# A change to a kernel

A Trainium2 kernel in Tile for eight cores. Each change is traced through the code before it is run; then its result is given, and at the end why.

## The inputs

From the reference program:

~~~python
kernel_name = 'mk_recurrent_d1_jaxref_r8_e9e358'
_drawn_inputs = setup_float32
def setup_float32(seed: int=0):
    np.random.seed(seed)
    _w = jnp.asarray
    def _L0_attn_setup():
        import jax, jax.numpy as jnp
        import numpy as np
        D_MODEL = 128
        NUM_HEADS = 16
        HEAD_DIM = D_MODEL // NUM_HEADS
        WINDOW = 128
        SCALE = HEAD_DIM ** (-0.5)
        key = jax.random.key(0)
        ks = jax.random.split(key, 5)
        B, S = (2, 256)
        x = jax.random.normal(ks[0], (B, S, D_MODEL), dtype=jnp.float32)
        init = lambda k: jax.random.normal(k, (D_MODEL, D_MODEL), dtype=jnp.float32) * D_MODEL ** (-0.5)
        return {'x': x, 'Wq': init(ks[1]), 'Wk': init(ks[2]), 'Wv': init(ks[3]), 'Wo': init(ks[4])}
    _L0_attn_in = _L0_attn_setup()
    def _L0_ffn_setup():
        import jax, jax.numpy as jnp
        import numpy as np
        E, D, F = (8, 128, 512)
        B, S = (4, 256)
        def _layernorm(x, g, b, eps=1e-05):
            mu = jnp.mean(x, axis=-1, keepdims=True)
            var = jnp.var(x, axis=-1, keepdims=True)
            return (x - mu) * jax.lax.rsqrt(var + eps) * g + b
        key = jax.random.key(0)
        ks = jax.random.split(key, 5)
        return {'input_features': jax.random.normal(ks[0], (B, S, D), jnp.float32), 'centroids': jax.random.normal(ks[1], (E, D), jnp.float32) * 0.1, 'ln_g': jnp.ones((E, D), jnp.float32), 'ln_b': jnp.zeros((E, D), jnp.float32), 'w1': jax.random.normal(ks[2], (E, F, D), jnp.float32) * (1.0 / np.sqrt(D).astype(np.float32)), 'b1': jnp.zeros((E, F), jnp.float32), 'w2': jax.random.normal(ks[3], (E, D, F), jnp.float32) * (1.0 / np.sqrt(F).astype(np.float32)), 'b2': jnp.zeros((E, D), jnp.float32)}
    _L0_ffn_in = _L0_ffn_setup()
    _d = {'L0_attn_x': _L0_attn_in['x'], 'L0_attn_Wq': _L0_attn_in['Wq'], 'L0_attn_Wk': _L0_attn_in['Wk'], 'L0_attn_Wv': _L0_attn_in['Wv'], 'L0_attn_Wo': _L0_attn_in['Wo'], 'L0_ffn_centroids': _L0_ffn_in['centroids'], 'L0_ffn_ln_g': _L0_ffn_in['ln_g'], 'L0_ffn_ln_b': _L0_ffn_in['ln_b'], 'L0_ffn_w1': _L0_ffn_in['w1'], 'L0_ffn_b1': _L0_ffn_in['b1'], 'L0_ffn_w2': _L0_ffn_in['w2'], 'L0_ffn_b2': _L0_ffn_in['b2']}
    _x0 = _d['L0_attn_x']
    _d['L0_attn_x'] = jax.random.normal(jax.random.fold_in(jax.random.key(0), 1), (4, 512, 128), dtype=_x0.dtype)
    del _x0
    return _d
def setup_float32(seed=0):
    import zlib
    import numpy as np
    out = dict(_drawn_inputs(seed))
    spreads = {'L0_ffn_ln_g': (1.0, 0.6),
     'L0_ffn_ln_b': (0.0, 0.8),
     'L0_ffn_b1': (0.0, 0.8),
     'L0_ffn_b2': (0.0, 0.8)}
    factors = {}
    for name, (base, spread) in spreads.items():
        noise = np.random.default_rng([zlib.crc32(name.encode()), seed]).standard_normal(out[name].shape)
        drawn = base * np.exp(spread * noise) if base else spread * noise
        out[name] = jnp.asarray(drawn.astype(out[name].dtype))
    for name, factor in factors.items():
        out[name] = (out[name] * factor).astype(out[name].dtype)
    return out
def setup_inputs():
    return {k: jnp.asarray(v).astype(jnp.bfloat16) for k, v in setup_float32(0).items()}
~~~

## The kernel

This version passes the check below.

~~~python
import numpy as np
import ml_dtypes
import concourse.bass as bass
from concourse import mybir
from concourse.libnrt import PhysicalAddress, logical_to_physical_core_id
from concourse.replica_groups import get_dma_mask_from_physical
from concourse.kernels.custom_comms.mesh import tile_mesh_allgather_device
BF = mybir.dt.bfloat16
F32 = mybir.dt.float32
U32 = mybir.dt.uint32
I32 = mybir.dt.int32
ALU = mybir.AluOpType
ACTF = mybir.ActivationFunctionType
AX = mybir.AxisListType
EPS = 1e-5
SCALE = 8.0 ** -0.5
BIG = 1e30
CAP = 64
SAFE = 64.0
GROUPS = [list(range(8))]
def input_shard_spec():
    all8 = ("core_a", "core_b", "hbm")
    return {
        "L0_attn_x": (("core_a", "core_b"), None, None),
        "L0_ffn_ln_g": (all8, None),
        "L0_ffn_ln_b": (all8, None),
        "L0_ffn_w1": (all8, None, None),
        "L0_ffn_b1": (all8, None),
        "L0_ffn_w2": (all8, None, None),
    }
def kernel(tc, ins, outs):
    nc = tc.nc
    x = ins["L0_attn_x"]
    out = outs[0]
    eye = np.eye(128, dtype=np.float32)
    k_np = np.zeros((128, 476), np.float32)
    k_np[:, 0:128] = eye
    k_np[:, 128:256] = eye[::-1]
    for p in range(128):
        k_np[p, 256 + (p // 8) % 4] = 1.0
    k_np[:, 260:268] = np.arange(8)
    k_np[:, 268:284] = np.tile(256 * np.arange(8), 2)
    k_np[:, 332:460] = np.triu(np.ones((128, 128)))
    for p in range(128):
        k_np[p, 460 + p // 8] = 1.0
    s_row = (256 * np.arange(8)[:, None] + np.arange(1, CAP + 1)[None, :]).reshape(1, 512)
    s_np = np.zeros((128, 644), np.float32)
    s_np[:, 0:512] = s_row
    s_np[:, 512:516] = s_row.reshape(4, 128).T
    s_np[:, 516:644] = eye
    c_s = nc.inline_tensor(s_np.astype(np.float16), name="c_slots")
    c_k = nc.inline_tensor(k_np.astype(ml_dtypes.bfloat16), name="c_const")
    nc.scalar.preload_act_table_set("natural_log_exp_and_others")
    with (
        tc.tile_pool(name="sb", bufs=1) as sb,
        tc.tile_pool(name="wp", bufs=10) as wkp,
        tc.tile_pool(name="wh", bufs=4) as wkh,
        tc.psum_pool(name="ps", bufs=1) as ps,
    ):
        def pair(tag, shape, dt, name):
            return ps.tile(shape, dt, name=name, tag=tag)
        def bank(tag, shape, dt, name):
            return ps.tile(shape, dt, name=name, tag=tag)
        x4 = sb.tile([128, 4, 128], BF, name="x4")
        nc.sync.dma_start(out=x4[:], in_=x[0].rearrange("(k p) d -> p k d", p=128))
        cid = sb.tile([128, 476], BF, name="cid")
        nc.scalar.dma_start(out=cid[:], in_=c_k[:, :])
        ident = cid[:, 0:128]
        base = cid[:, 268:284]
        tri = cid[:, 332:460]
        heads = cid[:, 460:476]
        wnat = sb.tile([128, 4, 128], BF, name="wnat")
        nc.sync.dma_start(out=wnat[:, 1, :], in_=ins["L0_attn_Wk"][:, :])
        nc.scalar.dma_start(out=wnat[:, 0, :], in_=ins["L0_attn_Wq"][:, :])
        w1n = sb.tile([128, 4, 128], BF, name="w1n")
        nc.sync.dma_start(out=w1n[:].rearrange("p c d -> p (c d)"), in_=ins["L0_ffn_w1"][0].rearrange("(p c) d -> p (c d)", c=4))
        w2n = sb.tile([128, 512], BF, name="w2n")
        nc.scalar.dma_start(out=w2n[:], in_=ins["L0_ffn_w2"][0])
        nc.sync.dma_start(out=wnat[:, 2, :], in_=ins["L0_attn_Wv"][:, :])
        nc.sync.dma_start(out=wnat[:, 3, :], in_=ins["L0_attn_Wo"][:, :])
        F16 = mybir.dt.float16
        kc = sb.tile([128, 644], F16, name="kc")
        nc.sync.dma_start(out=kc[:], in_=c_s[:, :])
        keys = kc[:, 0:512]
        gb = sb.tile([128, 2], BF, name="gb")
        nc.gpsimd.dma_start(out=gb[:, 0:1], in_=ins["L0_ffn_ln_g"][0].rearrange("(p o) -> p o", o=1))
        nc.gpsimd.dma_start(out=gb[:, 1:2], in_=ins["L0_ffn_ln_b"][0].rearrange("(p o) -> p o", o=1))
        b1r = sb.tile([128, 512], BF, name="b1r")
        nc.vector.memset(b1r[:], 0.0)
        nc.gpsimd.dma_start(out=b1r[0:1, :], in_=ins["L0_ffn_b1"][:, :])
        cent = sb.tile([128, 128], BF, name="cent")
        nc.vector.memset(cent[:], 0.0)
        nc.gpsimd.dma_start(out=cent[0:8, :], in_=ins["L0_ffn_centroids"][:, :])
        b2n = sb.tile([128, 128], BF, name="b2n")
        nc.vector.memset(b2n[:], 0.0)
        nc.gpsimd.dma_start(out=b2n[0:8, :], in_=ins["L0_ffn_b2"][:, :])
        E = mybir.EngineType
        order = tc.manual_schedule(engines={E.PE, E.Activation, E.DVE, E.Pool})
        order.__enter__()
        zeros = sb.tile([128, 512], BF, name="zeros")
        nc.vector.memset(zeros[:], 0.0)
        warm = bank("y", [128, 512], F32, "warm")
        for i in range(7):
            nc.tensor.matmul(warm[:], lhsT=zeros[:, 0:128], rhs=zeros[:], start=True, stop=True, skip_group_check=True)
        vh = nc.vector.partition_id() % 2
        sh = nc.sync.partition_id() % 2
        xe = sb.tile([128, 256], BF, name="xe")
        nc.sync.dma_start(out=xe[0:64, :], in_=x[0][bass.ds(sh * 384, 128), :].rearrange("(p t) d -> p (t d)", t=2))
        nc.sync.dma_start(out=xe[64:128, :], in_=x[0][bass.ds(sh * 128 + 128, 128), :].rearrange("(p t) d -> p (t d)", t=2))
        ones = sb.tile([128, 128], BF, name="ones")
        nc.vector.memset(ones[:], 1.0)
        on128 = sb.tile([128, 128], BF, name="on128")
        nc.vector.memset(on128[:], 1.0 / 128.0)
        vaug = sb.tile([128, 3, 16, 9], BF, name="vaug")
        nc.vector.memset(vaug[:, :, :, 8:9], 1.0)
        every = sb.tile([128, 7, 256], BF, name="every")
        nc.vector.memset(every[:], 0.0)
        xa = x4[:, bass.ds(vh * 3, 1), :].rearrange("p o d -> p (o d)")
        xb_ = x4[:, bass.ds(vh + 1, 1), :].rearrange("p o d -> p (o d)")
        xc = x4[:, bass.ds(2 - vh, 1), :].rearrange("p o d -> p (o d)")
        xs = [xa, xb_, xc]
        st = sb.tile([128, 3, 6], F32, name="st")
        mv = sb.tile([128, 3, 2], F32, name="mv")
        vv = sb.tile([128, 5], F32, name="vv")
        rr = sb.tile([128, 5], F32, name="rr")
        half = sb.tile([128, 1], F32, name="half")
        nc.vector.memset(half[:], -0.5)
        z = sb.tile([128, 3, 128], BF, name="z")
        zr = sb.tile([128, 384], BF, name="zr")
        zw = pair("c", [128, 1024], F32, "zw")
        zps = zw[:, 0:512].bitcast(BF)
        wf = zw[:, 512:1024]
        wt = sb.tile([128, 3, 128], BF, name="wt")
        aps = pair("b", [128, 2048], BF, "aps")
        cf = sb.tile([128, 12], F32, name="cf")
        ij = sb.tile([128, 128], BF, name="ij")
        kT = sb.tile([128, 384], BF, name="kT")
        qb = sb.tile([128, 256], BF, name="qb")
        qm = sb.tile([128, 4, 256], BF, name="qm")
        w1t = sb.tile([128, 512], BF, name="w1t")
        wsend1 = sb.tile([128, 512], BF, name="wsend1")
        wsend2 = sb.tile([128, 512], BF, name="wsend2")
        def normal(b, r):
            nc.vector.tensor_scalar(out=z[:, b, :], in0=xs[b], scalar1=mv[:, b, 0:1], scalar2=rr[:, r:r + 1], op0=ALU.subtract, op1=ALU.mult)
        gbf = sb.tile([128, 2], F32, name="gbf")
        nc.gpsimd.tensor_copy(gbf[:], gb[:])
        gn = sb.tile([128, 1], F32, name="gn")
        nc.gpsimd.tensor_scalar(out=gn[:], in0=gbf[:, 1:2], scalar1=gbf[:, 0:1], scalar2=1.0 / 128.0, op0=ALU.subtract, op1=ALU.mult)
        mone = sb.tile([128, 256], BF, name="mone")
        nc.gpsimd.affine_select(out=mone[:, 128:256], in_=ones[:], pattern=[[1, 128]], base=0, channel_multiplier=-1, compare_op=ALU.is_ge, fill=0.0)
        nc.gpsimd.affine_select(out=mone[:, 0:128], in_=ones[:], pattern=[[-1, 128]], base=0, channel_multiplier=1, compare_op=ALU.is_ge, fill=0.0)
        wgt = sb.tile([128, 2, 128], BF, name="wgt")
        nc.gpsimd.memset(wgt[:], 0.0)
        fold = sb.tile([128, 128], BF, name="fold")
        nc.gpsimd.tensor_scalar(out=fold[:], in0=ident, scalar1=gbf[:, 0:1], scalar2=gn[:], op0=ALU.mult, op1=ALU.add)
        for i in range(2):
            nc.tensor.transpose(aps[:, i * 128:(i + 1) * 128], wnat[:, i, :], ident)
        wps = pair("a", [128, 2048], BF, "wps")
        for c in range(4):
            nc.tensor.transpose(wps[:, c * 128:(c + 1) * 128], w1n[:, c, :], ident)
        for b in range(2):
            nc.vector.bn_stats(st[:, b, :], xs[b])
        for b in range(2):
            nc.vector.bn_aggr(mv[:, b, :], st[:, b, :])
        nc.vector.tensor_scalar_add(vv[:, 0:2], mv[:, 0:2, 1], EPS)
        nc.vector.tensor_scalar(out=vv[:, 2:4], in0=mv[:, 0:2, 1], scalar1=1.0 + EPS, scalar2=EPS + EPS * EPS, op0=ALU.mult, op1=ALU.add)
        nc.scalar.activation(rr[:, 0:4], vv[:, 0:4], ACTF.Ln)
        nc.scalar.activation(rr[:, 0:4], rr[:, 0:4], ACTF.Exp, scale=-0.5)
        nc.scalar.preload_act_table_set("exp_and_others")
        nc.vector.tensor_copy(ij[:], cid[:, bass.ds(vh * 128, 128)])
        nc.vector.tensor_copy(cf[:], cid[:, 256:268])
        normal(0, 0)
        normal(1, 1)
        for b in range(2):
            nc.tensor.transpose(zps[:, b * 128:(b + 1) * 128], z[:, b, :], ij[:])
        nc.vector.tensor_copy(wt[:, 0:2, :].rearrange("p a b -> p (a b)"), aps[:, 0:256])
        nc.vector.bn_stats(st[:, 2, :], xs[2])
        for b in range(2):
            nc.tensor.transpose(aps[:, 512 + b * 128:640 + b * 128], z[:, b, :], ident)
        nc.tensor.transpose(aps[:, 768:896], cent[:], ident)
        nc.tensor.transpose(aps[:, 256:384], wnat[:, 2, :], ident)
        w2v = w2n[:].rearrange("d (p c) -> d c p", c=4)
        nc.vector.tensor_copy(zr[:, 0:256], zps[:, 0:256])
        nc.vector.bn_aggr(mv[:, 2, :], st[:, 2, :])
        zn = sb.tile([128, 256], BF, name="zn")
        nc.vector.tensor_copy(zn[:], aps[:, 512:768])
        nc.vector.tensor_scalar_add(vv[:, 4:5], mv[:, 2, 1:2], EPS)
        nc.gpsimd.tensor_tensor(out=rr[:, 4:5], in0=vv[:, 4:5], in1=half[:], op=ALU.pow)
        rat = sb.tile([128, 2], F32, name="rat")
        nc.gpsimd.tensor_tensor(out=rat[:], in0=vv[:, 0:2], in1=rr[:, 0:2], op=ALU.mult)
        nc.gpsimd.tensor_tensor(out=rat[:], in0=rat[:], in1=rr[:, 2:4], op=ALU.mult)
        centT = sb.tile([128, 8], BF, name="centT")
        nc.vector.tensor_copy(centT[:], aps[:, 768:776])
        qps = bank("o", [128, 512], F32, "qps")
        kps = bank("y", [128, 512], F32, "kps")
        nc.tensor.matmul(qps[:, 0:256], lhsT=wt[:, 0, :], rhs=zr[:, 0:256], start=True, stop=True)
        nc.tensor.matmul(kps[:, 0:256], lhsT=wt[:, 1, :], rhs=zr[:, 0:256], start=True, stop=True)
        nc.scalar.copy(w1t[:], wps[:, 0:512])
        nc.vector.tensor_scalar(out=qm[:, 0, :], in0=qps[:, 0:256], scalar1=cf[:, 0:1], scalar2=None, op0=ALU.mult)
        nc.scalar.copy(kT[:, 0:256], kps[:, 0:256])
        nc.tensor.matmul(wf, lhsT=fold[:], rhs=w1t[:], start=True, stop=False)
        nc.tensor.matmul(wf.rearrange("d (c p) -> d c p", c=4), lhsT=on128[:], rhs=b1r[:].rearrange("o (p c) -> o c p", c=4), start=False, stop=True)
        nc.scalar.copy(wsend1[:], wf)
        nc.vector.tensor_copy(qb[:], qps[:, 0:256])
        normal(2, 4)
        wot = sb.tile([128, 128], BF, name="wot")
        sqk = sb.tile([128, 384], BF, name="sqk")
        sqq = sb.tile([128, 256], BF, name="sqq")
        def qmask(m):
            nc.vector.tensor_scalar(out=qm[:, m, :], in0=qb[:], scalar1=cf[:, m:m + 1], scalar2=None, op0=ALU.mult)
        def squares_k():
            nc.vector.tensor_tensor(out=sqk[:], in0=kT[:], in1=kT[:], op=ALU.mult)
        wall1 = sb.tile([128, 8, 512], BF, name="wall1")
        wall2 = sb.tile([128, 8, 512], BF, name="wall2")
        coll = tc.collective(replica_groups=GROUPS, shared_outs=[wall1[:], wall2[:]], sems=2)
        cw = coll.__enter__()
        def send1():
            return cw.remote_dma_broadcast_einops(wall1[:], wsend1[:], remote_sem=cw.sems[0], repeat="R p f -> S p R f")
        def send2(i1):
            i2 = cw.remote_dma_broadcast_einops(wall2[:], wsend2[:], remote_sem=cw.sems[1], repeat="R p f -> S p R f")
            cw.wait_inc(cw.sems[0], i1, acquire=[wall1[:]])
            cw.wait_inc(cw.sems[1], i2, acquire=[wall2[:]])
            coll.__exit__(None, None, None)
        opened = []
        def pv(P, gi, c0, kb, qb, h):
            nc.tensor.matmul(ops[:, qb * 144 + h * 9:qb * 144 + h * 9 + 9], lhsT=P[:, gi, c0:c0 + 128], rhs=vaug[:, kb, h, :],
                             start=not opened, stop=False, skip_group_check=True)
            opened.append(1)
        def keep_ge(ap, sign, n):
            nc.gpsimd.affine_select(out=ap, in_=ap, pattern=[[0, n], [-sign, 128]], base=0, channel_multiplier=sign,
                                    compare_op=ALU.is_ge, fill=0.0)
        def less_max(S, gi, c0, qb, h, nm):
            nc.tensor.matmul(S[:, gi, c0:c0 + 128], lhsT=nm[:, qb, h:h + 1].to_broadcast([128, 128]), rhs=ident, start=False, stop=True, skip_group_check=True)
        class Unit:
            def __init__(self, kind, gp, m=None):
                self.kind, self.gp, self.m = kind, gp, m
                self.heads = (lambda gi, mm: 4 * (2 * gp + gi) + mm)
            def mm(self, tag, nm=None):
                S = self.S = pair(tag, [128, 2, 512], F32, "S")
                gp, m = self.gp, self.m
                kw = dict(stop=(nm is None), skip_group_check=True)
                if self.kind == "ab":
                    for kb in range(2):
                        for gi in range(2):
                            r = slice(32 * (2 * gp + gi), 32 * (2 * gp + gi) + 32)
                            nc.tensor.matmul(S[:, gi, kb * 256:kb * 256 + 256], lhsT=kT[r, kb * 128:kb * 128 + 128], rhs=qm[r, m, :], start=True, **kw)
                            for qb_ in range(2 if nm is not None else 0):
                                less_max(S, gi, kb * 256 + qb_ * 128, qb_, self.heads(gi, m), nm)
                else:
                    for m in range(4):
                        for gi in range(2):
                            r = slice(32 * (2 * gp + gi), 32 * (2 * gp + gi) + 32)
                            nc.tensor.matmul(S[:, gi, m * 128:m * 128 + 128], lhsT=kT[r, 256:384], rhs=qm[r, m, 128:256], start=True, **kw)
                            if nm is not None:
                                less_max(S, gi, m * 128, 1, self.heads(gi, m), nm)
            def exp(self):
                self.P = wkp.tile([128, 2, 512], BF, name="P")
                nc.scalar.activation(self.P[:], self.S[:], ACTF.Exp, scale=SCALE)
            def mask(self, dve=False):
                P = self.P
                if dve:
                    nc.vector.tensor_tensor(out=P[:, :, 128:384], in0=P[:, :, 128:384], in1=mone[:].unsqueeze(1).to_broadcast([128, 2, 256]), op=ALU.mult)
                    return
                if self.kind == "ab":
                    keep_ge(P[:, :, 128:256], 1, 2)
                    keep_ge(P[:, :, 256:384], -1, 2)
                else:
                    keep_ge(P[:].rearrange("p g (m q) -> p (g m) q", m=4), -1, 8)
            def pv(self):
                P = self.P
                for gi in range(2):
                    if self.kind == "ab":
                        h = self.heads(gi, self.m)
                        pv(P, gi, 0, 0, 0, h)
                        pv(P, gi, 384, 1, 1, h)
                        pv(P, gi, 128, 0, 1, h)
                        pv(P, gi, 256, 1, 0, h)
                    else:
                        for m in range(4):
                            pv(P, gi, m * 128, 2, 1, self.heads(gi, m))
            def all(self, tag, nm):
                self.mm(tag, nm)
                self.exp()
                self.mask()
                self.pv()
        bad = sb.tile([128, 4], F32, name="bad")
        bmax = sb.tile([1, 2], F32, name="bmax")
        badb = sb.tile([128, 2], F32, name="badb")
        flag = sb.tile([1, 1], I32, name="flag")
        def squares_q():
            nc.vector.tensor_tensor(out=sqq[:], in0=qb[:], in1=qb[:], op=ALU.mult)
        def bound_mm(aff):
            for i, src in enumerate([sqk[:, 0:128], sqk[:, 128:256], sqk[:, 256:384], sqq[:, 0:128], sqq[:, 128:256]]):
                nc.tensor.matmul(aff[:, 16 * i:16 + 16 * i], lhsT=src, rhs=heads, start=True, stop=True, skip_group_check=True)
        def bound(aff):
            nc.vector.tensor_reduce(out=bad[:, 0:1], in_=aff[:, 0:48], op=ALU.max, axis=AX.X)
            nc.vector.tensor_reduce(out=bad[:, 1:2], in_=aff[:, 48:80], op=ALU.max, axis=AX.X)
        def overflow():
            nc.vector.scalar_tensor_tensor(out=pos[:], in0=mif[:], scalar=-256.0, in1=key[:], op0=ALU.mult, op1=ALU.add)
            nc.vector.tensor_reduce(out=bad[:, 2:3], in_=pos[:], op=ALU.max, axis=AX.X)
            nc.vector.tensor_scalar(out=bad[:, 3:4], in0=bad[:, 2:3], scalar1=CAP + 0.5, scalar2=1e15, op0=ALU.is_gt, op1=ALU.mult)
            nc.vector.tensor_scalar(out=badb[:], in0=bad[:, 0:2], scalar1=bad[:, 3:4], scalar2=None, op0=ALU.add)
        def check():
            nc.gpsimd.tensor_reduce(out=bmax[:], in_=badb[:], op=ALU.max, axis=AX.C)
            nc.gpsimd.tensor_scalar(out=flag[:], in0=bmax[:, 0:1], scalar1=bmax[:, 1:2], scalar2=(SAFE / SCALE) ** 2, op0=ALU.mult, op1=ALU.is_gt)
        def late_mm():
            lps = pair("a", [128, 1024], F32, "lps")
            for b in range(2):
                nc.tensor.matmul(lps[:, 256 + b * 128:384 + b * 128], lhsT=wgt[:, b, :], rhs=ident, start=True, stop=True, skip_group_check=True)
                nc.tensor.matmul(lps[:, 512 + b * 128:640 + b * 128], lhsT=keyh[:, b:b + 1].to_broadcast([128, 128]), rhs=kc[:, 516:644], start=True, stop=True, skip_group_check=True)
            bound_mm(lps)
            return lps
        def vproj():
            vps = bank("o", [128, 512], F32, "vps")
            for b in range(3):
                nc.tensor.matmul(vps[:, b * 128:(b + 1) * 128], lhsT=zr[:, b * 128:(b + 1) * 128], rhs=wt[:, 2, :], start=True, stop=True)
            nc.tensor.matmul(vps[:, 384:512], lhsT=wt[:, 1, :], rhs=zr[:, 256:384], start=True, stop=True)
            return vps
        def vcopy(vps):
            nc.scalar.copy(vaug[:, :, :, 0:8], vps[:, 0:384].rearrange("p (b h c) -> p b h c", b=3, h=16))
        mx = sb.tile([128, 2, 8], F32, name="mx")
        mi = sb.tile([128, 2, 8], U32, name="mi")
        al = sb.tile([128, 2], F32, name="al")
        mif = sb.tile([128, 2], F32, name="mif")
        oneh = sb.tile([128, 2, 8], BF, name="oneh")
        wgT = sb.tile([128, 256], BF, name="wgT")
        ra = sb.tile([128, 2], F32, name="ra")
        u1 = sb.tile([128, 2, 128], BF, name="u1")
        posm = sb.tile([128, 2, 8], F32, name="posm")
        key = sb.tile([128, 2], F32, name="key")
        pos = sb.tile([128, 2], F32, name="pos")
        sel = sb.tile([128, 2, 8, 64], BF, name="sel")
        selT = sb.tile([128, 4, 256], BF, name="selT")
        keyh = sb.tile([128, 2], F16, name="keyh")
        krow = sb.tile([128, 256], F16, name="krow")
        kcol = sb.tile([128, 4], F32, name="kcol")
        nc.gpsimd.tensor_copy(kcol[:], kc[:, 512:516])
        usl = sb.tile([128, 512], BF, name="usl")
        iota8 = cf[:, 4:12].unsqueeze(1).to_broadcast([128, 2, 8])
        def aff_mm():
            aff = bank("y", [128, 512], F32, "aff")
            for b in range(2):
                nc.tensor.matmul(aff[:, b * 8:(b + 1) * 8], lhsT=zn[:, b * 128:(b + 1) * 128], rhs=centT[:], start=True, stop=True)
            return aff
        def route1(aff):
            nc.tensor.matmul(aff[:, 16:32], lhsT=ident, rhs=base, start=True, stop=False, skip_group_check=True)
            nc.tensor.matmul(aff[:, 16:24], lhsT=tri, rhs=oneh[:, 0, :], start=False, stop=True, skip_group_check=True)
            nc.tensor.matmul(aff[:, 24:32], lhsT=ones[:], rhs=oneh[:, 0, :], start=False, stop=False, skip_group_check=True)
            nc.tensor.matmul(aff[:, 24:32], lhsT=tri, rhs=oneh[:, 1, :], start=False, stop=True, skip_group_check=True)
        def route2(aff):
            nc.vector.tensor_tensor(out=posm[:], in0=aff[:, 16:32].rearrange("p (b e) -> p b e", b=2), in1=oneh[:], op=ALU.mult)
            nc.vector.tensor_reduce(out=key[:], in_=posm[:], op=ALU.max, axis=AX.X)
        def route4():
            for b in range(2):
                nc.vector.tensor_scalar(out=sel[:, b].rearrange("p e s -> p (e s)"), in0=keys, scalar1=key[:, b:b + 1], scalar2=None, op0=ALU.is_equal)
        def slots_mm():
            for b in range(2):
                nc.tensor.matmul(ups[:], lhsT=u1[:, b, :], rhs=sel[:, b].rearrange("p e s -> p (e s)"), start=(b == 0), stop=(b == 1))
        def slots(ups):
            nc.vector.tensor_copy(usl[:], ups[:])
        def selt(*slices):
            for q in slices:
                nc.vector.tensor_scalar(out=selT[:, q], in0=krow[:], scalar1=kcol[:, q:q + 1], scalar2=None, op0=ALU.is_equal)
        def expert1(hp, c):
                for e in range(8):
                    nc.tensor.matmul(hp[:, e * 64:(e + 1) * 64], lhsT=wall1[:, e, c * 128:(c + 1) * 128], rhs=usl[:, e * 64:(e + 1) * 64], start=True, stop=True)
        def relu(hp):
            hT = wkh.tile([128, 512], BF, name="hT")
            nc.vector.tensor_scalar_max(hT[:], hp[:, 0:512], 0.0)
            return hT
        def expert2(hT, c):
                for e in range(8):
                    o = 64 * (e % 2)
                    nc.tensor.matmul(yacc[o:o + 64, e // 2, :], lhsT=hT[:, e * 64:(e + 1) * 64], rhs=wall2[:, e, c * 128:(c + 1) * 128],
                                     start=(c == 0 and e < 2), stop=False, skip_group_check=True)
        rl = sb.tile([128, 2, 16], F32, name="rl")
        on = sb.tile([128, 2, 16, 8], BF, name="on")
        oT = sb.tile([128, 256], BF, name="oT")
        ysl = sb.tile([128, 4, 128], BF, name="ysl")
        th = sb.tile([128, 256], F32, name="th")
        w = sb.tile([128, 256], F32, name="w")
        gt = sb.tile([128, 256], BF, name="gt")
        res = sb.tile([128, 256], BF, name="res")
        def normalize():
            nc.vector.reciprocal(rl[:], ov[:, :, :, 8])
            nc.vector.tensor_tensor(out=on[:], in0=ov[:, :, :, 0:8], in1=rl[:].unsqueeze(3).to_broadcast([128, 2, 16, 8]), op=ALU.mult)
        def mix():
            otps = pair("b", [128, 2048], BF, "otps")
            for b in range(2):
                nc.tensor.transpose(otps[:, b * 128:(b + 1) * 128], on[:, b].rearrange("p h c -> p (h c)"), ij[:])
            nc.vector.tensor_copy(oT[:], otps[:, 0:256])
        def spin(n):
            for i in range(n):
                nc.tensor.matmul(ops[:, 384:512], lhsT=zeros[:, 0:128], rhs=zeros[:, 0:128], start=False, stop=False, skip_group_check=True)
        def zero(t):
            nc.tensor.matmul(t, lhsT=zeros[:, 0:128], rhs=zeros[:], start=True, stop=True, skip_group_check=True)
        def y_mm():
            for t in range(2):
                y = yps[:, t * 128:(t + 1) * 128]
                nc.tensor.matmul(y, lhsT=zn[:, t:256:2], rhs=ident, start=(t == 0), stop=False, skip_group_check=True)
                nc.tensor.matmul(y, lhsT=wgT[:, t:256:2], rhs=b2n[:], start=False, stop=False, skip_group_check=True)
        def y_late():
            for t in range(2):
                y = yps[:, t * 128:(t + 1) * 128]
                for q in range(4):
                    nc.tensor.matmul(y, lhsT=selT[:, q, t:256:2], rhs=ysl[:, q, :], start=False, stop=(q == 3), skip_group_check=True)
        def gate():
            nc.scalar.activation(th[:], yps[:, 0:256], ACTF.Tanh, scale=0.5)
            nc.vector.scalar_tensor_tensor(out=w[:], in0=th[:], scalar=1.0, in1=yps[:, 0:256], op0=ALU.add, op1=ALU.mult)
        def project():
            for t in range(2):
                nc.tensor.matmul(sps[:, t * 128:(t + 1) * 128], lhsT=oT[:, t:256:2], rhs=wot[:], start=True, stop=True)
        def combine():
            nc.vector.scalar_tensor_tensor(out=gt[:], in0=sps[:, 0:256], scalar=0.5, in1=w[:], op0=ALU.mult, op1=ALU.mult)
            nc.vector.tensor_tensor(out=res[:], in0=gt[:], in1=xe[:], op=ALU.add)
        U = [Unit("ab", 0, 0), Unit("ab", 1, 0), Unit("ab", 0, 1), Unit("ab", 1, 1), Unit("ab", 0, 2), Unit("ab", 0, 3),
             Unit("c", 0), Unit("c", 1), Unit("ab", 1, 2), Unit("ab", 1, 3)]
        i1 = send1()
        aff = aff_mm()
        U[0].mm("a")
        for b in range(2):
            nc.vector.max(mx[:, b, :], aff[:, b * 8:(b + 1) * 8])
        nc.scalar.activation(al[:], mx[:, :, 0], ACTF.Tanh, scale=0.5)
        U[0].exp()
        for b in range(2):
            nc.vector.max_index(mi[:, b, :], mx[:, b, :], aff[:, b * 8:(b + 1) * 8])
        nc.tensor.transpose(aps[:, 896:1024], z[:, 2, :], ij[:])
        nc.vector.tensor_copy(zr[:, 256:384], aps[:, 896:1024])
        nc.vector.tensor_copy(wt[:, 2, :], aps[:, 256:384])
        U[1].mm("c")
        U[1].exp()
        for c in range(4):
            nc.tensor.transpose(aps[:, 1024 + c * 128:1152 + c * 128], w2v[:, c, :], ident)
        nc.vector.tensor_copy(mif[:], mi[:, :, 0])
        nc.vector.tensor_tensor(out=oneh[:], in0=iota8, in1=mif[:].unsqueeze(2).to_broadcast([128, 2, 8]), op=ALU.is_equal)
        qmask(1)
        nc.vector.tensor_copy(wsend2[:], aps[:, 1024:1536])
        nc.gpsimd.tensor_scalar(out=al[:], in0=al[:], scalar1=0.5, scalar2=0.5, op0=ALU.mult, op1=ALU.add)
        nc.gpsimd.tensor_tensor(out=ra[:], in0=rat[:], in1=al[:], op=ALU.mult)
        def gated(b, eng):
            eng.tensor_scalar(out=u1[:, b, :], in0=z[:, b, :], scalar1=ra[:, b:b + 1], scalar2=al[:, b:b + 1], op0=ALU.mult, op1=ALU.add)
        gated(0, nc.gpsimd)
        gated(1, nc.gpsimd)
        send2(i1)
        U[0].mask()
        vps = vproj()
        vcopy(vps)
        route1(aff)
        U[2].mm("b")
        U[2].exp()
        route2(aff)
        U[3].mm("a")
        U[3].exp()
        route4()
        nc.vector.tensor_copy(kT[:, 256:384], vps[:, 384:512])
        nc.gpsimd.tensor_tensor(out=wgt[:, :, 0:8], in0=oneh[:], in1=al[:].unsqueeze(2).to_broadcast([128, 2, 8]), op=ALU.mult)
        nc.gpsimd.tensor_copy(keyh[:], key[:])
        U[1].mask()
        ups = bank("y", [128, 512], F32, "ups")
        qmask(2)
        qmask(3)
        for i in range(2):
            zero(ups[:])
        slots_mm()
        ops = bank("o", [128, 512], F32, "ops")
        ov = ops[:, 0:288].rearrange("p (b h c) -> p b h c", b=2, h=16)
        U[0].pv()
        U[4].mm("c")
        U[4].exp()
        U[5].mm("b")
        U[5].exp()
        slots(ups)
        squares_k()
        squares_q()
        U[1].pv()
        U[2].mask()
        U[3].mask()
        U[4].mask()
        U[5].mask()
        h0 = bank("y", [128, 512], F32, "hp")
        expert1(h0, 0)
        t0 = relu(h0)
        lps = late_mm()
        nc.vector.tensor_copy(wgT[:], lps[:, 256:512])
        nc.vector.tensor_copy(krow[:], lps[:, 512:768])
        bound(lps)
        U[2].pv()
        spin(3)
        U[3].pv()
        U[6].mm("c")
        U[6].exp()
        h2 = bank("y", [128, 512], F32, "hp")
        expert1(h2, 2)
        t2 = relu(h2)
        U[7].mm("b")
        U[7].exp()
        h1 = pair("a", [128, 1024], F32, "hp")
        expert1(h1, 1)
        t1 = relu(h1)
        U[6].mask()
        U[7].mask()
        U[4].pv()
        U[8].mm("c")
        U[8].exp()
        yacc = bank("y", [128, 4, 128], F32, "yacc")
        expert2(t0, 0)
        h3 = pair("a", [128, 1024], F32, "hp")
        expert1(h3, 3)
        U[9].mm("b")
        U[9].exp()
        U[8].mask()
        overflow()
        check()
        t3 = relu(h3)
        selt(0, 1)
        expert2(t2, 2)
        expert2(t1, 1)
        expert2(t3, 3)
        U[5].pv()
        U[6].pv()
        selt(2)
        U[9].mask(dve=True)
        selt(3)
        yps = pair("c", [128, 1024], F32, "yps")
        nc.scalar.copy(ysl[:], yacc[:])
        for i in range(7, 10):
            U[i].pv()
        sps = pair("a", [128, 1024], F32, "sps")
        wops = sps[:, 768:1024].bitcast(BF)
        nc.tensor.transpose(wops[:, 0:128], wnat[:, 3, :], ident)
        nc.scalar.copy(wot[:], wops[:, 0:128])
        y_mm()
        normalize()
        y_late()
        mix()
        gate()
        project()
        rv = nc.values_load(flag[0:1, 0:1], engines=(E.PE, E.Activation, E.DVE, E.Pool), min_val=0, max_val=1)
        with tc.If(rv > 0) as cond:
            nl = sb.tile([128, 128], BF, name="nl")
            nu = sb.tile([128, 128], BF, name="nu")
            na = sb.tile([128, 128], BF, name="na")
            cz = sb.tile([128, 128], BF, name="cz")
            nc.gpsimd.memset(cz[:], 0.0)
            nc.gpsimd.memset(na[:], -BIG)
            nc.gpsimd.affine_select(out=nl[:], in_=cz[:], pattern=[[-1, 128]], base=0, channel_multiplier=1, compare_op=ALU.is_ge, fill=-BIG)
            nc.gpsimd.affine_select(out=nu[:], in_=cz[:], pattern=[[1, 128]], base=0, channel_multiplier=-1, compare_op=ALU.is_ge, fill=-BIG)
            mm = sb.tile([128, 2, 16], F32, name="mm")
            nm = sb.tile([128, 2, 16], BF, name="nm")
            mk = dict(skip_group_check=True)
            for h in range(16):
                m, r = h % 4, slice(32 * (h // 4), 32 * (h // 4) + 32)
                S = pair("b", [128, 2, 512], F32, "S")
                nc.tensor.matmul(S[:, 0, 256:384], lhsT=ident, rhs=na[:], start=True, stop=True, **mk)
                nc.tensor.matmul(S[:, 0, 0:256], lhsT=qm[r, m, 0:128], rhs=kT[r, 0:256], start=True, stop=False, **mk)
                nc.tensor.matmul(S[:, 0, 128:256], lhsT=ident, rhs=nl[:], start=False, stop=True, **mk)
                nc.tensor.matmul(S[:, 1, 0:384], lhsT=qm[r, m, 128:256], rhs=kT[r, 0:384], start=True, stop=False, **mk)
                nc.tensor.matmul(S[:, 1, 0:128], lhsT=ident, rhs=nu[:], start=False, stop=False, **mk)
                nc.tensor.matmul(S[:, 1, 256:384], lhsT=ident, rhs=nl[:], start=False, stop=True, **mk)
                nc.vector.tensor_reduce(out=mm[:, :, h], in_=S[:, :, 0:384], op=ALU.max, axis=AX.X)
            nc.vector.tensor_scalar(out=nm[:], in0=mm[:], scalar1=-1.0, scalar2=None, op0=ALU.mult)
            zero(ops[:])
            for m in range(4):
                for gp in range(2):
                    Unit("ab", gp, m).all("b", nm)
            for gp in range(2):
                Unit("c", gp).all("b", nm)
            normalize()
            mix()
            project()
            lost = sb.tile([128, 2, 8], BF, name="lost")
            full = sb.tile([128, 2], F32, name="full")
            nc.vector.tensor_scalar(out=full[:], in0=pos[:], scalar1=CAP + 0.5, scalar2=None, op0=ALU.is_gt)
            nc.vector.tensor_tensor(out=lost[:], in0=oneh[:], in1=full[:].unsqueeze(2).to_broadcast([128, 2, 8]), op=ALU.mult)
            tp2 = pair("b", [128, 2048], BF, "tp2")
            for b in range(2):
                nc.tensor.transpose(tp2[:, b * 128:(b + 1) * 128], u1[:, b, :], ident)
                nc.tensor.transpose(tp2[0:8, 256 + b * 128:384 + b * 128], lost[:, b, :], ident)
            uT = sb.tile([128, 256], BF, name="uT")
            ng = sb.tile([128, 256], BF, name="ng")
            nc.vector.tensor_copy(uT[:], tp2[:, 0:256])
            nc.vector.memset(ng[:], 0.0)
            nc.vector.tensor_scalar(out=ng[0:8, :], in0=tp2[0:8, 256:512], scalar1=BIG, scalar2=BIG, op0=ALU.mult, op1=ALU.subtract)
            for e in range(8):
                H = pair("b", [128, 4, 256], F32, "H")
                for c in range(4):
                    nc.tensor.matmul(H[:, c, :], lhsT=ident[:, e:e + 1].to_broadcast([128, 128]), rhs=ng[:], start=True, stop=False)
                    nc.tensor.matmul(H[:, c, :], lhsT=wall1[:, e, c * 128:(c + 1) * 128], rhs=uT[:], start=False, stop=True)
                hL = wkp.tile([128, 4, 256], BF, name="P")
                nc.vector.tensor_scalar_max(hL[:], H[:], 0.0)
                for c in range(4):
                    for t in range(2):
                        nc.tensor.matmul(yps[:, t * 128:(t + 1) * 128], lhsT=hL[:, c, t:256:2], rhs=wall2[:, e, c * 128:(c + 1) * 128],
                                         start=False, stop=False, skip_group_check=True)
            gate()
            combine()
        with cond.Else():
            combine()
        order.__exit__(None, None, None)
        with tc.collective(replica_groups=GROUPS, shared_outs=[every[:]], sems=1, stream="out") as cc_:
            recv = cc_.sems[0]
            for arm in tc.SwitchCoreId([mybir.EngineType.Pool], n=512):
                rank = arm.logical % 8
                dst = PhysicalAddress.from_phys(
                    logical_to_physical_core_id(arm.logical - rank, arm.node_id_4), node_id=arm.node_id_4)
                if rank != 0:
                    mask = get_dma_mask_from_physical(arm.pa.phys, dst.phys)
                    for b in range(2):
                        d = 64 * (b ^ (rank & 1))
                        cc_.remote_dma(every[d:d + 64, rank - 1, :], res[64 * b:64 * b + 64, :], remote_sem=recv, dma_engine_mask=mask,
                                       pid=dst.pnc, routing_id=dst.rid)
                else:
                    cc_.wait_entry_barrier(synchronizes=[every[:]])
                    n_inc = 0
                    for r in range(1, 8):
                        src = logical_to_physical_core_id(arm.logical + r, arm.node_id_4)
                        n_inc += 2 * bin(get_dma_mask_from_physical(src, arm.pa.phys)).count("1")
                    cc_.wait_inc(recv, n_inc, acquire=[every[:]])
        orow = out[:, :, :].rearrange("a s d -> (a s) d").rearrange("(k p t) d -> p k (t d)", p=128, t=2)
        nc.scalar.dma_start(out=orow[:, 0, :], in_=res[:])
        nc.sync.dma_start(out=orow[:, 1:8, :], in_=every[:])
~~~

## The check

Each version is built for the chip and then run in the instruction-level simulator with its race detector on. The run must end, and the outputs must be finite and agree with the reference within bounds. A version can fail by a data race, a semaphore race, a deadlock, NaN or inf, wrong values, a read of memory that it has not written, or a refusal by the build. The simulator fills memory that was never written with NaN and refuses most reads of bytes that still belong to an earlier tile. Tile gives a tile its slot at its first write; tiles of one tag take their slots in the order in which the code first writes them, while other ready work may be reordered; a deadlock over slots is found when the kernel is built.

## Change 1, to the kernel above

~~~diff
--- before.py
+++ after.py
@@ -384,11 +384,13 @@
         def normalize():
             nc.vector.reciprocal(rl[:], ov[:, :, :, 8])
             nc.vector.tensor_tensor(out=on[:], in0=ov[:, :, :, 0:8], in1=rl[:].unsqueeze(3).to_broadcast([128, 2, 16, 8]), op=ALU.mult)
-        def mix():
-            otps = pair("b", [128, 2048], BF, "otps")
+        def turn():
+            otps = sps[:, 512:640].bitcast(BF)
             for b in range(2):
                 nc.tensor.transpose(otps[:, b * 128:(b + 1) * 128], on[:, b].rearrange("p h c -> p (h c)"), ij[:])
-            nc.vector.tensor_copy(oT[:], otps[:, 0:256])
+            return otps
+        def turned(otps):
+            nc.vector.tensor_copy(oT[:], otps)
         def spin(n):
             for i in range(n):
                 nc.tensor.matmul(ops[:, 384:512], lhsT=zeros[:, 0:128], rhs=zeros[:, 0:128], start=False, stop=False, skip_group_check=True)
@@ -532,9 +534,7 @@
         y_mm()
         normalize()
         y_late()
-        mix()
-        gate()
-        project()
+        otps = turn()
         rv = nc.values_load(flag[0:1, 0:1], engines=(E.PE, E.Activation, E.DVE, E.Pool), min_val=0, max_val=1)
         with tc.If(rv > 0) as cond:
             nl = sb.tile([128, 128], BF, name="nl")
@@ -566,7 +566,7 @@
             for gp in range(2):
                 Unit("c", gp).all("b", nm)
             normalize()
-            mix()
+            turned(turn())
             project()
             lost = sb.tile([128, 2, 8], BF, name="lost")
             full = sb.tile([128, 2], F32, name="full")
@@ -595,6 +595,9 @@
             gate()
             combine()
         with cond.Else():
+            turned(otps)
+            gate()
+            project()
             combine()
         order.__exit__(None, None, None)
         with tc.collective(replica_groups=GROUPS, shared_outs=[every[:]], sems=1, stream="out") as cc_:
~~~

### Trace

1. The diff, hunk by hunk.
 - `mix()` is split. `turn()` transposes into `sps[:, 512:640].bitcast(BF)` instead of a new tile of tag "b", and `turned(otps)` copies to `oT`.
 - Before the branch, `mix()`, `gate()` and `project()` are replaced by `otps = turn()`.
 - In the If arm, `mix()` becomes `turned(turn())`.
 - The Else arm gains `turned(otps)`, `gate()` and `project()` ahead of `combine()`.
 - Touched: PSUM tags "a", "b" and "c" (`yps`), and SBUF tiles `oT`, `th`, `w`.

2. Shapes and bytes of the new view. `sps` is [128, 1024] F32, 4096 bytes per partition, so two banks: columns 0:512 and 512:1024. Columns 512:640 are 128 words, or 512 bytes, which bitcast to 256 bf16 columns at the start of the second bank. For b=0 the transpose writes bf16 columns 0:128, and for b=1 columns 128:256. `oT` is [128, 256], so `tensor_copy(oT[:], otps)` matches. `on` and `ij` are BF and the output is BF, which a transpose requires. The Trainium skill's PSUM page says a 2-byte transpose writes two slots as one word and is right where runs are even and start on a 4-byte boundary. Runs of 128 from bytes 0 and 256 satisfy that.

3. Does `sps` exist when `turn()` runs? `sps = pair("a", ...)` stands before `wops`, and the first `turn()` call stands after `y_late()`. The closure therefore finds it. Its first write is still the transpose into `wops[:, 0:128]`, so its place in tag "a" behind `h3` is unchanged.

4. Do the new bytes collide with others in `sps`? `wops` is `sps[:, 768:1024]`, with 128 bf16 used, so words 768:832. `otps` is words 512:640 and `project()` writes words 0:256. All are disjoint. The transposes clear the second bank's written-bits on their quadrants, but nothing accumulates there. `project()` uses `start=True, stop=True` on the first bank only, so no partial sum is lost.

5. Could the PE write `otps` while ScalarE still reads `wops` in the same bank through `nc.scalar.copy(wot[:], wops[:, 0:128])`? The columns differ but the bank × quadrants are the same, a collision pair by the PSUM page. Both accesses go through the one tile `sps`, and Tile serializes any same-bank pair of two engines within a tensor. The transposes of `turn()` come later in code, so they wait for that copy. The bank tracking closes it.

6. DVE reads `otps` in the second bank in `turned`. The next PE writer is `project()`, in the first bank, and it needs `oT`, which is that read's output. `combine()` reads `sps[:, 0:256]` after `project()`. In `gate()`, ScalarE reads `yps`, then DVE reads `yps` with `th` as an input, so the two readers are sequential. `yps` is tag "c", a different pair from `sps`, so PE in `project()` cannot meet them.

7. Else arm, traced: DVE `turned(otps)` reads transposes issued before the branch. ScalarE tanh reads `yps`, finished by `y_late()`. DVE forms `w`. PE `project()` reads `oT` and `wot`. DVE `combine()` reads `sps`, `w`, `xe`. Every input has a writer either before the branch or earlier in this arm. Engines used are PE, Activation and DVE, and `values_load(... engines=(E.PE, E.Activation, E.DVE, E.Pool) ...)` gives each of them the branch value.

8. If arm: is anything now missing that the removed calls supplied? `oT` is written by `turned(turn())` before its `project()`. `th` and `w` are written by the arm's own `gate()` before `combine()`. `yps` accumulates with `start=False` after `y_late()`, and no reader of the earlier value is needed. The first `otps` is simply unread here. The second `turn()` overwrites the same words, ordered behind the first by PE order, and `normalize()` rewrites `on` after the first transposes have read it, a tracked write-after-read.

9. Slots: `oT`, `th` and `w` now have their first write inside the If arm and a further write in Else. Could the Else arm see an unassigned or released tile? `gt` and `res` already have that shape: `combine()` writes them in both arms and nowhere before. Their tags are unique with `bufs=1`, so no rival tile wants the bytes. SBUF does not grow, since no tile is added.

10. Tag "b" loses its two `otps` tiles, the one before the branch and the one in the If arm. Its sequence is now U[9]'s `S`, then the If arm's `S` tiles. U[9]'s `S` is released by `U[9].exp()`, long before the branch. Tag "a" ends with `sps`, held to `combine()`, with nothing queued behind it. Tag "c" ends with `yps`. In the If arm, `Unit(...).all("b", nm)`, `tp2` and `H` use only "b", each freed by its own readers. No slot wait forms a cycle.

11. Waits on the branch: `flag` comes from `check()` on Pool, from `badb`, both far earlier than `normalize()`. PE reaches `values_load` after `turn()`, which needs only `on` from DVE, and DVE issues `normalize()` before its own load. ScalarE's last earlier work is the `wot` copy. No engine waits on something behind the branch.

12. Values: the Else arm computes transpose, copy, tanh gate, projection and combine with the operands the old sequence used. `Tanh` belongs with `exp` in the set preloaded as `exp_and_others`, so moving it under the branch changes no table. `ij` still restores query order.

13. Weighing: no step produced a fault. The riskiest new access is the transpose into the second bank of `sps` beside ScalarE's read of `wops`, closed by both being views of the one tile `sps` in a tracked bank. Next is the first write of `oT`, `th`, `w` within arms, closed by their unique single-slot tags. The forecast is that the version passes.

Verdict before the run: it passes the check (chance of passing: 88 in 100).

### Result

The version passed the check.

## Why change 1 passed

A near version deadlocked:

~~~text
concourse.bass_interp.DeadlockException: Deadlock detected!
Tile S_664 (needed by I-665, InstMatmult from kernel.py::554) is waiting for a slot of tag 'b' of pool 'ps' (bufs=1); all of that tag's slots are held by otps_633.
If the tiles on a line above must be live at the same time, raise bufs= for their tag or give some of them another tag.
Core 0, ins I-666, InstMatmult from kernel.py::555 deadlocked waiting for instruction I-665, InstMatmult from kernel.py::554 to start in instruction I-666
Core 0, ins I-667, InstMatmult from kernel.py::556 deadlocked waiting for instruction I-666, InstMatmult from kernel.py::555 to start in instruction I-667
[cut]
~~~

From that version to this one:

~~~diff
--- before.py
+++ after.py
@@ -386,10 +386,10 @@
             nc.vector.tensor_tensor(out=on[:], in0=ov[:, :, :, 0:8], in1=rl[:].unsqueeze(3).to_broadcast([128, 2, 16, 8]), op=ALU.mult)
         def turn():
-            otps = pair("b", [128, 2048], BF, "otps")
+            otps = sps[:, 512:640].bitcast(BF)
             for b in range(2):
                 nc.tensor.transpose(otps[:, b * 128:(b + 1) * 128], on[:, b].rearrange("p h c -> p (h c)"), ij[:])
             return otps
         def turned(otps):
-            nc.vector.tensor_copy(oT[:], otps[:, 0:256])
+            nc.vector.tensor_copy(oT[:], otps)
         def spin(n):
             for i in range(n):
~~~

The change splits `mix()` so that the transposes stay before the branch while their reader, `turned(otps)`, moves into the Else arm. The result of the first `turn()` must therefore stay live past the start of the If arm, which comes first in code and writes `S = pair("b", [128, 2, 512], F32, "S")`. That is where it could most easily have broken.

The line that keeps it right is `otps = sps[:, 512:640].bitcast(BF)`. The transposes land in unused words of `sps`, a tag "a" tile already held until `combine()`, so tag "b" is free when the arm's first `S` is written.

In the near version the line was `otps = pair("b", [128, 2048], BF, "otps")`. Its last reader stood in the Else arm, after the If arm's code, and `ps` has `bufs=1`. The message says exactly this: `S_664` waits for tag 'b', "all of that tag's slots are held by otps_633". The later matmuls, I-666 and I-667, queue behind I-665.

The rule, from the message and the tile language: a one-slot tag serves its next tile only after every access to the previous one.

Inside `sps` the words are disjoint: `otps` 512:640, `wops` used in 768:832, `project()` 0:256.

On a chip. No chip run of this version is shown, and a pass in the simulator leaves that open.

The trace in hindsight. The forecast was right. Step 10 decides it: tag "b" loses its `otps` tiles, U[9]'s `S` is freed by its exp, and "No slot wait forms a cycle". It does not spell out that a tag "b" `otps` read only in Else would have blocked the If arm, which is the hazard removed. Steps 2 and 4 recount correctly: 128 words hold 256 bf16 columns, and the ranges are disjoint. Step 5's doubt about the shared bank is closed by bank tracking within one tile, and the pass agrees in the simulator. Step 9's slot doubt about `oT`, `th` and `w` is settled by the pass.

Step 8 is true: the arm's `normalize()` rewrites `on` after the first `turn()` has read it and before the second. Step 12 misplaces the transpose, which runs before the branch and not in the Else arm, as step 7 has it; the values are the same. Step 11's "needs only `on` from DVE" leaves out `ij` and the wait for the `wot` copy that step 5 names; both come before the branch, so its conclusion stands.

To carry over. When a PSUM tile's last read moves into the Else arm, check whether the If arm, earlier in code, first writes another tile of the same one-slot tag; a view of a tile already live across the branch avoids that wait.
